# A change to a kernel

A Trainium2 kernel in raw Bass. Each change is traced through the code before it is run; then its result is given, and at the end why.

## The inputs

From the reference program:

~~~python
kernel_name = 'mk_flamingo_gated_d2_seqx_r4_f7f04f'
~~~

The reference program's inputs, by name, type and shape:

~~~text
x: float32 [1, 2048, 256]
ctx_1024: float32 [1, 1601, 256]
mask_BxS2_bf1: bool [1, 1601]
g_xattn: float32 [2]
g_ffn: float32 [2]
L0_xattn_gm: float32 [256]
L0_xattn_bm: float32 [256]
L0_xattn_gl: float32 [256]
L0_xattn_bl: float32 [256]
L0_xattn_Wq: float32 [256, 1024]
L0_xattn_Wk: float32 [256, 1024]
L0_xattn_Wv: float32 [256, 1024]
L0_xattn_Wo: float32 [1024, 256]
L0_ffn_W1: float32 [1024, 256]
L0_ffn_b1: float32 [1024]
L0_ffn_W2: float32 [256, 1024]
L0_ffn_b2: float32 [256]
L0_ffn_scale: float32 []
L1_xattn_Wq: float32 [256, 256]
L1_xattn_bq: float32 [256]
L1_xattn_Wk: float32 [256, 256]
L1_xattn_bk: float32 [256]
L1_xattn_Wv: float32 [256, 256]
L1_xattn_bv: float32 [256]
L1_xattn_Wo: float32 [256, 256]
L1_xattn_bo: float32 [256]
L1_ffn_wqkv: float32 [2, 256, 1536]
L1_ffn_q_scale: float32 [2, 64]
L1_ffn_k_scale: float32 [2, 64]
L1_ffn_wo: float32 [2, 512, 256]
L1_ffn_ln_g: float32 [2, 256]
L1_ffn_ln_b: float32 [2, 256]
L1_ffn_w1: float32 [2, 256, 1364]
L1_ffn_b1: float32 [2, 1364]
L1_ffn_w2: float32 [2, 682, 256]
L1_ffn_b2: float32 [2, 256]
~~~

## The kernel

This version passes the check below. Parts that the changes do not touch are left out, as marked.

~~~python
import numpy as np
import concourse.bass as bass
from concourse import mybir
from contextlib import ExitStack
fp32 = mybir.dt.float32
fp16 = mybir.dt.float16
bf16 = mybir.dt.bfloat16
int32 = mybir.dt.int32
ALU = mybir.AluOpType
ACT = mybir.ActivationFunctionType
AX = mybir.AxisListType
P = 128
S, D = 2048, 256
CTX = 1601
ST = S // P
CT = -(-CTX // P)
CLAST = CTX - (CT - 1) * P
DK = D // P
EPS = 1e-5
BANK = 512
# ... lines 21 to 34 left out
    return engine.scalar_tensor_tensor(out=lo, in0=x, scalar=FF_SCALE, in1=hi, op0=ALU.mult, op1=ALU.subtract)
# ... lines 36 to 51 left out
class Memory:
    def __init__(self, nc, ctx):
        self.nc, self.ctx, self.sems, self.free = nc, ctx, {}, []
        self.X = self.sbuf("X", [P, ST, D])
        self.ident = self.sbuf("ident", [P, P])
        self.gate = self.sbuf("gate", [P, 4])
        self.mean = self.sbuf("mean", [P, ST])
        self.rstd = self.sbuf("rstd", [P, ST])
        self.PS = ctx.enter_context(nc.psum_tensor("PS", [P, 8, BANK], fp32))
    def sbuf(self, name, shape, dtype=fp32):
        return self.ctx.enter_context(self.nc.sbuf_tensor(name, shape, dtype))
    def sem(self, name):
        self.sems[name] = self.free.pop() if self.free else self.ctx.enter_context(self.nc.semaphore(name))
        return self.sems[name]
    def give_back(self, prefix, sp):
        ended = [self.sems.pop(name) for name in list(self.sems) if name.startswith(prefix)]
        for sem in ended:
            sp.sem_clear(sem)
        self.free += ended
def token_statistics(nc, m, name, src, T, twice=False, sems=None, loads=None):
    sems = sems or name
    with ExitStack() as own:
        sb = lambda n, s, d=fp32: own.enter_context(nc.sbuf_tensor(f"{name}_{n}", s, d))
        stats = sb("stats", [P, T, 6])
        work = sb("work", [P, 8, T])
        mean, rstd = m.mean[:, 0:T], m.rstd[:, 0:T]
        stats_done, step = m.sem(f"{sems}_stats"), m.sem(f"{sems}_step")
        root_wanted, root_done = m.sem(f"{sems}_rootw"), m.sem(f"{sems}_root")
# ... lines 80 to 82 left out
                def _(sp):
                    loads(sp)
# ... lines 85 to 92 left out
                def chain(ins):
                    done[0] += 1
                    ins.then_inc(step, 1)
                    dve.wait_ge(step, done[0])
# ... lines 97 to 120 left out
            def _(act):
                nc.scalar.preload_act_table(ACT.Sqrt)
                for i in range(2 if twice else 1):
                    act.wait_ge(root_wanted, i + 1)
                    nc.scalar.activation(work[:, 7, :], work[:, 6, :], ACT.Sqrt).then_inc(root_done, 1)
def layernorm_transposed(nc, m, name, src, dst, dst0, groups, affine=None, twice=False, sems=None, loads=None):
# ... lines 127 to 129 left out
        staged = [own.enter_context(nc.sbuf_tensor(f"{name}_staged{i}", [P, 4, D], fp32)) for i in range(2)]
        normed, transposed, moved = m.sem(f"{sems}_normed"), m.sem(f"{sems}_tr"), m.sem(f"{sems}_mv")
# ... lines 132 to 166 left out
        for s, (c0, n) in enumerate(spans):
# ... lines 168 to 179 left out
        last = nc.vector.tensor_copy(r, m.PS[a:a + 1, 0:4, :].rearrange("p b c -> p (b c)"))
    last.then_inc(reduced, 1)
def context_attention(nc, m, x_d, ident_d, gates_d, ctx_d, mask_d, valid_d, aux_k_d, aux_q_d, affines_d, wq_d, wk_d, wv_d, wo_d):
    with ExitStack() as own:
        sb = lambda n, s, d=fp32: own.enter_context(nc.sbuf_tensor(f"a_{n}", s, d))
# ... lines 185 to 190 left out
        K_hi, K_lo = ([sb(f"K_{part}{e}", [P, KEYS], fp16) for e in range(2)] for part in ("hi", "lo"))
        Q_hi, Q_lo = ([sb(f"Q_{part}{e}", [P, S], fp16) for e in range(2)] for part in ("hi", "lo"))
        V = [sb(f"V{e}", [P, KT, P]) for e in range(2)]
        probs = [sb(f"probs{i}", [P, 2 * BANK]) for i in range(4)]
        prob_sums = [sb(f"prob_sums{i}", [P, 2 * BANK]) for i in range(2)]
        ones = sb("ones", [P, AD])
        wqkv = [sb(f"w{n}", [P, DK, P]) for n in "qkv"]
        w_hi, w_lo = ([sb(f"w{n}_{part}", [P, DK, P], fp16) for n in "qkv"] for part in ("hi", "lo"))
        W_SCALE = 64.0
        wo = sb("wo", [P, D])
# ... lines 201 to 206 left out
        squares = [[sb(f"squares{j}{i}", [P, BANK], bf16) for i in range(4)] for j in range(2)]
        head_ones = sb("head_ones", [P, 32], bf16)
        peaks, top, bound = sb("peaks", [P, 3]), sb("top", [1, 3]), sb("bound", [1, 1])
# ... lines 210 to 212 left out
        stats = [sb(f"stats{i}", [P, n, 6]) for i, n in enumerate((CT, ST))]
        work = [sb(f"work{i}", [P, 8, n]) for i, n in enumerate((CT, ST))]
        means = [(sb("ctx_mean", [P, CT]), sb("ctx_rstd", [P, CT])), (m.mean, m.rstd)]
        ctx_tile = lambda t: probs[t // 4][:, t % 4 * D:(t % 4 + 1) * D]
        staged = prob_sums
        NKU, NQU, NVU = -(-KEYS // BANK), S // BANK, -(-KT // 4)
        UNITS, NORMS = NKU + NQU + NVU, NKU + NQU
        CHUNKS = S // BANK
        STEPS = CHUNKS * KT
        MIXES = ST // 2
        SCALE = AD ** -0.5
# ... lines 224 to 249 left out
        projected, split_hi, unit_free = (m.sem(f"a_{n}") for n in ("projected", "hi", "unit_free"))
# ... lines 251 to 258 left out
        squared, normed, peaked, peaks_turned, topped, bounded = (
            m.sem(f"a_{n}") for n in ("squared", "normed", "peaked", "peaks_turned", "topped", "bounded"))
# ... lines 261 to 266 left out
        stats_done, ln_step, root_wanted, root_done = (m.sem(f"a_{n}") for n in ("stats", "ln_step", "root_wanted", "root_done"))
        ln_staged, ln_turned, ln_moved, ln_split = (m.sem(f"a_{n}") for n in ("ln_staged", "ln_turned", "ln_moved", "ln_split"))
        GROUPS = [(0, range(4 * g, min(4 * g + 4, CT)), 4 * g * P) for g in range(-(-CT // 4))]
# ... lines 270 to 284 left out
        with nc.Block() as block:
# ... lines 286 to 658 left out
            def _(dve):
                steps = [0]
                def chain(ins):
                    steps[0] += 1
                    ins.then_inc(ln_step, 1)
                    dve.wait_ge(ln_step, steps[0])
                def statistics(kind, tiles):
                    for t in tiles:
                        x = m.X[:, t, :] if kind else ctx_tile(t)
                        nc.vector.bn_stats(stats[kind][:, t, :], x).then_inc(stats_done, 1)
# ... lines 669 to 912 left out
                    for j in (2 * half_chunk, 2 * half_chunk + 1):
                        invert(PAIRS - 1, CHUNKS - 1, j)
                    scale_half(half_chunk)
                for u, bank in enumerate(LAST_MIX_BANKS):
# ... lines 917 to 923 stand in the diff
        sb = lambda n, s, d=fp32: own.enter_context(nc.sbuf_tensor(f"b_{n}", s, d))
        W1T, W2T = sb("W1T", [P, DK, H]), sb("W2T", [P, HT, D])
        b1, b2, scale = sb("b1", [P, HT]), sb("b2", [P, 2, D]), sb("scale", [P, 1])
        stats, work = sb("stats", [P, ST, 6]), sb("work", [P, 8, ST])
        staged = [sb(f"staged{i}", [P, 4, D]) for i in range(2)]
# ... lines 929 to 932 left out
        hidden_hi, hidden_lo = ([sb(f"hidden_{part}{i}", [P, HT, BANK], fp16) for i in range(2)] for part in ("hi", "lo"))
        W1_hi, W2_hi, yT_hi = sb("W1_hi", [P, DK, H], fp16), sb("W2_hi", [P, HT, D], fp16), sb("yT_hi", [P, DK, S], fp16)
        W1_lo, W2_lo, yT_lo = sb("W1_lo", [P, DK, H], fp16), sb("W2_lo", [P, HT, D], fp16), sb("yT_lo", [P, DK, S], fp16)
        out_b = [sb(f"out{i}", [P, BANK]) for i in range(2)]
        w1_in, w2_in, scaled = (m.sem(f"b_{n}") for n in ("w1_in", "w2_in", "scaled"))
        loaded, first_done, pairs_in = m.sem("b_loaded"), m.sem("b_first"), m.sem("b_pairs")
        stats_done, ln_step, root_wanted, root_done = (m.sem(f"b_{n}") for n in ("stats", "ln_step", "root_wanted", "root_done"))
        staged_done, turned, moved = (m.sem(f"b_{n}") for n in ("staged", "turned", "moved"))
        blocked, outer, updated = (m.sem(f"b_{n}") for n in ("blocked", "outer", "updated"))
        up, acted, down, biased, added = (m.sem(f"b_{n}") for n in ("up", "acted", "down", "biased", "added"))
# ... lines 943 to 945 left out
        with nc.Block() as block:
            @block.sync
            def _(sp):
                sp.dma_start(W1T[:], w1_d).then_inc(w1_in, 16)
                sp.dma_start(W2T[:], w2_d).then_inc(w2_in, 16)
                sp.dma_start(b1[:], b1_d).then_inc(loaded, 16)
                sp.dma_start(b2[:], b2_d.partition_broadcast(P)).then_inc(loaded, 16)
# ... lines 953 to 958 stand in the diff
                pool.wait_ge(w_hi, 1)
                for t in range(HT):
                    cols = slice(t * P, (t + 1) * P)
                    take_lo(nc.gpsimd, W1_lo[:, :, cols], W1T[:, :, cols], W1_hi[:, :, cols]).then_inc(w_split, 1)
                pool.wait_ge(w_hi, 2)
                take_lo(nc.gpsimd, W2_lo[:], W2T[:], W2_hi[:]).then_inc(w_split, 1)
            @block.tensor
            def _(pe):
                def turn_group(g):
                    pe.wait_ge(staged_done, g + 1)
                    if g >= 2:
                        pe.wait_ge(moved, g - 1)
                    for k in range(DK):
                        for j in range(4):
                            last = nc.tensor.transpose(m.PS[:, LN_BANK + 2 * (g % 2) + k, j * P:(j + 1) * P],
                                                       staged[g % 2][:, j, k * P:(k + 1) * P], m.ident[:])
# ... lines 975 to 990 left out
                def raise_tiles(c, tiles):
                    pe.wait_ge(y_split, c + 1)
                    for t in tiles:
                        pe.wait_ge(w_split, t + 1)
                        if c * HT + t >= 4:
                            pe.wait_ge(acted, c * HT + (t - 3))
# ... lines 997 to 1055 left out
                def chain(ins):
                    steps[0] += 1
                    ins.then_inc(ln_step, 1)
                    dve.wait_ge(ln_step, steps[0])
# ... lines 1060 to 1161 left out
CH_HEADS, CH_D = 16, 16
GROUP = 4
LH, LD = 8, 64
INNER = LH * LD
# ... lines 1166 to 1168 left out
    def __init__(self, nc, m, sources):
        self.nc, self.sources = nc, sources
        self.hi, self.lo = m.sbuf("qkv_hi", [P, DK, 3 * INNER], fp16), m.sbuf("qkv_lo", [P, DK, 3 * INNER], fp16)
        self.s = {n: m.sem(f"d_{n}") for n in self.SIGNALS}
    def load(self, sp, raw, l):
        sp.dma_start(raw[:], self.sources[l]).then_inc(self.s["w_in"], 16)
# ... lines 1175 to 1177 left out
        for k, cols in self.PIECES:
            x = raw[:, k, cols]
            nc.gpsimd.tensor_scalar(x, x, FF_SCALE, None, ALU.mult).then_inc(s["qkv_scaled"], 1)
        for i, (k, cols) in enumerate(self.PIECES):
            pool.wait_ge(s["qkv_scaled"], l * n + i + 1)
            take_hi(nc.gpsimd, self.hi[:, k, cols], raw[:, k, cols]).then_inc(s["qkv_hi"], 1)
        for i, (k, cols) in enumerate(self.PIECES):
            pool.wait_ge(s["qkv_hi"], l * n + i + 1)
            take_lo(nc.gpsimd, self.lo[:, k, cols], raw[:, k, cols], self.hi[:, k, cols]).then_inc(s["qkv_split"], 1)
def add_projected(nc, m, name, src, w, bias, gate):
    with ExitStack() as own:
        sb = lambda n, s, d=fp32: own.enter_context(nc.sbuf_tensor(f"{name}_{n}", s, d))
# ... lines 1190 to 1193 left out
        with nc.Block() as block:
# ... lines 1195 to 1212 left out
            def _(act):
                for g in range(ST // 4):
                    for k in range(DK):
                        act.wait_ge(turned, 2 * g + k + 1)
                        nc.scalar.activation(srcT[:, k, g * BANK:(g + 1) * BANK], m.PS[:, 2 * g + k, :],
                                             ACT.Copy).then_inc(moved, 1)
            @block.vector
            def _(dve):
                for u in range(ST // 2):
                    dve.wait_ge(mixed, u + 1)
                    if u >= 2:
                        dve.wait_ge(added, u - 1)
                    nc.vector.tensor_tensor(biased_sum[u % 2][:], m.PS[:, u, :], bias, ALU.add).then_inc(biased, 1)
                    dve.wait_ge(biased, u + 1)
# ... lines 1227 to 1233 stand in the diff
        wo, bo = sb("wo", [P, DK, D]), sb("bo", [P, 2, D])
        attended = sb("attended", [P, ST, D])
        bound = sb("bound", [1, 1])
        with ExitStack() as inner:
            si = lambda n, s, d=fp32: inner.enter_context(nc.sbuf_tensor(f"c_{n}", s, d))
            V = si("V", [P, CT, CH_HEADS, 32])
            xT = si("xT", [P, DK, S])
            Kop = [si(f"Kop{i}", [P, CTX], fp16) for i in range(2)]
            Qop = [si(f"Qop{i}", [P, S], fp16) for i in range(2)]
            MAX_ROWS, OPERANDS = (32, 96), 12 * 16
            rows_in, ops_in = m.sem("c_rows_in"), [m.sem(f"c_ops_in{i}") for i in range(2)]
            def load_k(sp, h):
                row = 16 * (h % 8)
                for r, part in ((0, 0), (16, 1), (48, 0)):
                    for half in range(2):
                        sp.dma_start(Kop[h % 2][64 * half + r:64 * half + r + 16, :],
                                     k_parts[part][row:row + 16, h // 8, :]).then_inc(ops_in[h % 2], 16)
            def load_q(sp, h):
                row = 16 * (h % 8)
                for r, part in ((0, 0), (16, 0), (48, 1)):
                    for half in range(2):
                        sp.dma_start(Qop[h % 2][64 * half + r:64 * half + r + 16, :],
# ... lines 1256 to 1344 stand in the diff
                                                    start=True, stop=True)
# ... lines 1346 to 1396 stand in the diff
            TURN_AT = 1
            STEP_BANKS = [(0, 2, 6)[n % 3] for n in range(2 * TILES - 1)] + [2]
            EXPED_FOR = {0: -3, 1: 0, 2: -1, 2 * TILES - 1: 2 * TILES - 2}
            partial, negated = si("partial", [P, 1, 2, ST]), si("negated", [P, ST])
            qkv_raw = si("qkv_raw", [P, DK, 3 * INNER])
            spans = [(0, CTX)]
            MAX_SCORED, MAX_REDUCED = ST * len(spans) + 1, ST * len(spans) + 2
            row_cleared, max_scored, max_reduced = (m.sem(f"c_{n}") for n in ("row_cleared", "max_scored", "max_reduced"))
            scored, exped, applied, copied = (m.sem(f"c_{n}") for n in ("scored", "exped", "applied", "copied"))
            turned, inverted, normed, values_in = (m.sem(f"c_{n}") for n in ("turned", "inverted", "normed", "values_in"))
            krows = lambda t: P if t % CT < CT - 1 else CLAST
            with nc.Block() as block:
                @block.sync
                def _(sp):
                    pw.load(sp, qkv_raw, 0)
                    for h in range(2, CH_HEADS):
                        sp.wait_ge(applied, (h - 1) * CT)
                        load_k(sp, h)
                        load_q(sp, h)
                @block.gpsimd
                def _(pool):
                    pw.split(pool, qkv_raw, 0)
                @block.tensor
                def _(pe):
                    bits = pe.value_load(bound[0:1, 0:1].bitcast(int32))
                    def maxima(e, base):
# ... lines 1423 to 1430 left out
                        for row in MAX_ROWS:
                            for t in range(ST):
                                last = nc.tensor.matmul(m.PS[row:row + 1, t // 4, (t % 4) * P:(t % 4 + 1) * P],
                                                        negated[:, t:t + 1], m.ident[:], start=True, stop=True,
                                                        tile_position=(0, row))
# ... lines 1436 to 1564 left out
GT = -(-HID // P)
DEPTH = 2
V_RING, K_RING, Z_RING = 6, 4, 3
ROOTS_FIRST, NORM_STEPS, SQUARE_CLIP = 3, 5, (1e-12 * FF_SCALE) ** 2
# ... lines 1569 to 1578 left out
    def __init__(self, sb):
        self.tables, self.scales = sb("tables", [P, 2, ST, 2, LD]), sb("scales", [P, 2, 2, LD])
        self.masks, self.wo = sb("masks", [P, 2, 2 * P]), sb("wo", [P, 4, D])
        self.w1_hi, self.w1_lo = sb("w1_hi", [P, DK, 2, GT, P], fp16), sb("w1_lo", [P, DK, 2, GT, P], fp16)
        self.w2_hi, self.w2_lo = sb("w2_hi", [P, GT, D], fp16), sb("w2_lo", [P, GT, D], fp16)
        self.raw = [sb(f"raw{i}", [P, BANK]) for i in range(RAW)]
        self.b1, self.b2, self.aff = sb("b1", [P, 2, GT]), sb("b2", [P, 2, D]), sb("aff", [P, 2, DK])
# ... lines 1586 to 1591 left out
    for dst, src in ((wm.b1, w["b1"]), (wm.b2, w["b2"].partition_broadcast(P)), (wm.aff, w["aff"])):
# ... lines 1593 to 1606 left out
        sb = lambda n, sh, d=fp32: own.enter_context(nc.sbuf_tensor(f"{name}_{n}", sh, d))
        tables, scales, masks, wo = wm.tables, wm.scales, wm.masks, wm.wo
        qkv = pw.hi, pw.lo
        zw = [sb(f"zw{i}", [P, 2 * (P + 2)]) for i in range(Z_RING)]
        zw_hi, zw_lo = ([sb(f"zw_{part}{i}", [P, DK, P], fp16) for i in range(Z_RING)] for part in ("hi", "lo"))
        kT, qT, V = sb("kT", [P, 4, K_RING, P]), sb("qT", [P, 4, P]), sb("V", [P, V_RING, LH, LD])
        squares = sb("squares", [P, 16, LD])
# ... lines 1614 to 1616 left out
        kept = sb("kept", [P, 16, LD])
        norms, minus_half = sb("norms", [P, 6, 16]), sb("minus_half", [P, 16])
        scores, probs = sb("scores", [P, LH, 2 * P]), sb("probs", [P, LH, 2 * P])
# ... lines 1620 to 1630 left out
            def _(sp):
                load_ffn(sp, wm, w, l, s)
# ... lines 1633 to 1654 left out
                def project(bank, w, c):
                    cols = slice(c * BANK, (c + 1) * BANK)
                    hi, lo = zw_hi[w % Z_RING], zw_lo[w % Z_RING]
                    for k in range(DK):
                        last = split_matmul(nc, bank, (hi[:, k, :], lo[:, k, :]), (qkv[0][:, k, cols], qkv[1][:, k, cols]),
                                            k == 0, k == DK - 1)
                    return last
# ... lines 1662 to 2053 left out
    def __init__(self, nc, m, sb, Z, shift, wm, s):
        self.nc, self.m, self.Z, self.shift, self.wm, self.s = nc, m, Z, shift, wm, s
        self.shifted = [sb(f"shifted{i}", [P, 4, D]) for i in range(2)]
        self.stats, self.work = sb("stats", [P, 4, 6]), sb("work", [P, 8, 4])
        self.mean, self.rstd = sb("mean", [P, 4]), sb("rstd", [P, 4])
        self.hT = sb("hT", [P, DK, BANK])
        self.hT_hi, self.hT_lo = ([sb(f"hT_{part}{i}", [P, DK, BANK], fp16) for i in range(2)] for part in ("hi", "lo"))
        self.steps = 0
# ... lines 2062 to 2069 left out
        nc, bank = self.nc, self.m.PS[:, self.SHIFT_BANKS[c], :]
# ... lines 2071 to 2106 left out
    def chain(self, dve, ins):
        self.steps += 1
        ins.then_inc(self.s["step"], 1)
        dve.wait_ge(self.s["step"], self.steps)
    def statistics(self, dve, l, c):
        nc, stats, work = self.nc, self.stats, self.work
# ... lines 2113 to 2117 left out
        me, mo, qe, qo = stats[:, :, 1], stats[:, :, 4], stats[:, :, 2], stats[:, :, 5]
# ... lines 2119 to 2125 left out
        self.chain(dve, nc.vector.scalar_tensor_tensor(out=work[:, 5, :], in0=work[:, 2, :], scalar=1.0 / D,
                                                       in1=work[:, 3, :], op0=ALU.mult, op1=ALU.add))
        nc.vector.tensor_tensor(work[:, 6, :], work[:, 4, :], work[:, 5, :], ALU.add).then_inc(self.s["root_wanted"], 1)
    def stage(self, dve, l, c):
        nc = self.nc
        dve.wait_ge(self.s["root_done"], l * CH + c + 1)
        self.chain(dve, nc.vector.reciprocal(self.rstd[:], self.work[:, 7, :]))
        for j in range(4):
            x = self.shifted[c % 2][:, j, :]
            last = nc.vector.tensor_scalar(x, x, self.mean[:, j:j + 1], self.rstd[:, j:j + 1], ALU.subtract, ALU.mult)
        last.then_inc(self.s["staged"], 1)
# ... lines 2137 to 2146 left out
        sb = lambda n, sh, d=fp32: own.enter_context(nc.sbuf_tensor(f"{name}_{n}", sh, d))
# ... lines 2148 to 2151 left out
        hidden_hi, hidden_lo = ([sb(f"hidden_{part}{i}", [P, GT, BANK], fp16) for i in range(2)] for part in ("hi", "lo"))
# ... lines 2153 to 2161 left out
            def _(sp):
                if after_it:
                    pw.load(sp, qkv_raw, l + 1)
                    load_attention(sp, wm, tables, after_it, s)
            @block.gpsimd
            def _(pool):
                if after_it:
                    pw.split(pool, qkv_raw, l + 1)
                for c in range(2, CH):
                    tn.copy_first_half(pool, l, c)
# ... lines 2172 to 2281 left out
def local_transformer(nc, m, tables, layers, pw, out_d):
    s = {n: m.sem(f"d_{n}") for n in ATTENTION_SIGNALS + FFN_SIGNALS}
    with ExitStack() as own:
        sb = lambda n, sh, d=fp32: own.enter_context(nc.sbuf_tensor(f"d_{n}", sh, d))
# ... lines 2286 to 2288 left out
        def loads(sp):
            load_attention(sp, wm, tables, layers[0], s)
# ... lines 2291 to 2294 left out
            def _(dve):
                for t in range(ST):
                    nc.vector.tensor_scalar(Z[:, t, :], m.X[:, t, :], m.mean[:, t:t + 1], m.rstd[:, t:t + 1],
                                            ALU.subtract, ALU.mult)
            @block.gpsimd
            def _(pool):
                nc.gpsimd.memset(shift[:], 0.0).then_inc(shift_cleared, 1)
                pool.wait_ge(shift_cleared, 1)
                nc.gpsimd.tensor_copy(shift[:, 0, 1:P], m.ident[:, 0:P - 1])
                nc.gpsimd.tensor_copy(shift[:, 1, 0:1], m.ident[:, P - 1:P])
# ... lines 2305 to 2309 left out
        with nc.Block() as block:
            @block.vector
            def _(dve):
                for c in range(4):
                    x = m.X[:, 4 * c:4 * c + 4, :].rearrange("p t d -> p (t d)")
                    nc.vector.scalar_tensor_tensor(out=x, in0=Z[:, 4 * c:4 * c + 4, :].rearrange("p t d -> p (t d)"),
                                                   scalar=m.gate[:, 3:4], in1=x, op0=ALU.mult,
                                                   op1=ALU.add).then_inc(mixed_in, 1)
            @block.sync
            def _(sp):
                for c in range(4):
                    sp.wait_ge(mixed_in, c + 1)
                    sp.dma_start(out_d[4 * c * P:4 * (c + 1) * P, :].rearrange("(t p) d -> p t d", p=P),
                                 m.X[:, 4 * c:4 * c + 4, :]).then_inc(stored, 16)
                sp.wait_ge(stored, 64)
LAYER_INPUTS = ("wqkv", "scales", "wo", "w1", "b1", "w2", "b2", "aff")
def flamingo_blocks(nc, d):
    q_parts = [nc.dram_tensor(f"q_part{i}", (P, DK, S), fp16, kind="Internal").ap() for i in range(2)]
    k_parts = [nc.dram_tensor(f"k_part{i}", (P, DK, CTX), fp16, kind="Internal").ap() for i in range(2)]
    layers = [{n: d[f"l1f_{n}{l}"] for n in LAYER_INPUTS} for l in range(DEPTH)]
    with ExitStack() as ctx:
# ... lines 2331 to 2340 stand in the diff
    half = np.arange(0, LD, 2, dtype=f)
    inv_freq = (f(1.0) / f(10000.0) ** (half / f(LD))).astype(f)
    pos = np.arange(S, dtype=f)
    angle = np.tile((pos[:, None] * inv_freq[None, :]).astype(f), 2)
    base = ((half + f(0.4 * LD)) / f(1.4 * LD)).astype(f)
    power = ((pos - S // 2) / f(P // 2)).astype(f)
    scale = np.tile((base[None, :] ** power[:, None]).astype(f), 2)
    cos, sin = np.cos(angle), np.sin(angle) * np.repeat(np.array([-1, 1], f), LD // 2)
    table = np.stack([np.stack([8 * cos * scale, cos / scale], 1), np.stack([8 * sin * scale, sin / scale], 1)])
# ... lines 2350 to 2358 left out
def lay_out(a):
    rows = lambda w, n: w.reshape(n, P, -1).transpose(1, 0, 2)
# ... lines 2361 to 2407 left out
~~~

## The check

Each version is built for the chip and then run in the instruction-level simulator with its race detector on. The run must end, and the outputs must be finite and agree with the reference within bounds. A version can fail by a data race, a semaphore race, a deadlock, NaN or inf, wrong values, a read of memory that it has not written, or a refusal by the build. The simulator fills memory that was never written with NaN and refuses most reads of bytes that still belong to an earlier tile.

## Change 1, to the kernel above

~~~diff
--- before.py
+++ after.py
@@ -917,7 +917,7 @@
                     add(PAIRS - 1, u, bank)
 H = 1024
 HT = H // P
-def lora_ffn(nc, m, w1_d, b1_d, w2_d, b2_d, scale_d):
+def lora_ffn(nc, m, w1_d, b1_d, w2_d, b2_d, scale_d, prefetch):
     CH = S // BANK
     PAIRED = 8
     with ExitStack() as own:
@@ -953,6 +953,7 @@
                 sp.dma_start(scale[:], scale_d.partition_broadcast(P)).then_inc(loaded, 16)
                 sp.wait_ge(first_done, 1)
                 sp.dma_start(pairs[:], first[1:2 * PAIRED + 1, :]).then_inc(pairs_in, 16)
+                prefetch(sp)
                 m.give_back("a_", sp)
             @block.gpsimd
             def _(pool):
@@ -1227,7 +1228,22 @@
                     x = m.X[:, 2 * u:2 * u + 2, :].rearrange("p t d -> p (t d)")
                     nc.vector.scalar_tensor_tensor(out=x, in0=biased_sum[u % 2][:], scalar=gate, in1=x,
                                                    op0=ALU.mult, op1=ALU.add).then_inc(added, 1)
-def narrow_attention(nc, m, rows_d, ctxT_d, wq_d, wk_d, wv_d, wo_d, bqk_d, bv_d, bo_d, q_parts, k_parts, pw):
+class ContextInputs:
+    def __init__(self, nc, m, own, sources):
+        sb = lambda n, s: own.enter_context(nc.sbuf_tensor(f"c_{n}", s, fp32))
+        self.sources = sources
+        self.cT, self.w = sb("cT", [P, DK * CTX]), sb("wqkv", [P, 3, DK, D])
+        self.bqk, self.bv = sb("bqk", [P, 2, 2]), sb("bv", [P, D])
+        self.loaded = m.sem("c_loaded")
+        self.LOADED = 6 * 16
+    def load(self, sp):
+        ctxT_d, wq_d, wk_d, wv_d, bqk_d, bv_d = self.sources
+        sp.dma_start(self.cT[:].rearrange("p (k n) -> p k n", k=DK), ctxT_d).then_inc(self.loaded, 16)
+        for i, w_d in enumerate((wq_d, wk_d, wv_d)):
+            sp.dma_start(self.w[:, i], w_d).then_inc(self.loaded, 16)
+        sp.dma_start(self.bqk[:], bqk_d).then_inc(self.loaded, 16)
+        sp.dma_start(self.bv[:], bv_d.partition_broadcast(P)).then_inc(self.loaded, 16)
+def narrow_attention(nc, m, ci, rows_d, wo_d, bo_d, q_parts, k_parts, pw):
     SCALE = CH_D ** -0.5
     with ExitStack() as own:
         sb = lambda n, s, d=fp32: own.enter_context(nc.sbuf_tensor(f"c_{n}", s, d))
@@ -1256,89 +1272,121 @@
                                      q_parts[part][row:row + 16, h // 8, :]).then_inc(ops_in[h % 2], 16)
             with ExitStack() as proj:
                 sp_ = lambda n, s, d=fp32: proj.enter_context(nc.sbuf_tensor(f"c_{n}", s, d))
-                cT = sp_("cT", [P, DK, CTX])
-                w = [sp_(f"w{n}", [P, DK, D]) for n in "qkv"]
-                bqk, bv = sp_("bqk", [P, 2, 2]), sp_("bv", [P, D])
-                full = [sp_("q", [P, 2, S]), sp_("k", [P, 2, CTX])]
+                cT, w, bqk, bv = ci.cT[:].rearrange("p (k n) -> p k n", k=DK), ci.w, ci.bqk, ci.bv
                 hi = [sp_("qh", [P, 2, S], fp16), sp_("kh", [P, 2, CTX], fp16)]
                 lo = [sp_("ql", [P, 2, S], fp16), sp_("kl", [P, 2, CTX], fp16)]
-                loaded, kept_q, kept_k = m.sem("c_loaded"), m.sem("c_kept_q"), m.sem("c_kept_k")
-                def loads(sp):
-                    sp.dma_start(cT[:], ctxT_d).then_inc(loaded, 16)
-                    for w_sb, w_dram in zip(w, (wq_d, wk_d, wv_d)):
-                        sp.dma_start(w_sb[:], w_dram).then_inc(loaded, 16)
-                    sp.dma_start(wo[:], wo_d).then_inc(loaded, 16)
-                    sp.dma_start(bqk[:], bqk_d).then_inc(loaded, 16)
-                    sp.dma_start(bv[:], bv_d.partition_broadcast(P)).then_inc(loaded, 16)
-                    sp.dma_start(bo[:], bo_d.partition_broadcast(P)).then_inc(loaded, 16)
-                    for i in range(2):
-                        for row in MAX_ROWS:
-                            sp.dma_start(Kop[i][row:row + 16, :], rows_d[0, :, 0:CTX]).then_inc(rows_in, 16)
-                            sp.dma_start(Qop[i][row:row + 16, :], rows_d[1, :, :]).then_inc(rows_in, 16)
-                layernorm_transposed(nc, m, "c_ln", m.X, xT, 0, 4, loads=loads)
-                projected, acted, split_hi, used = (m.sem(f"c_{n}") for n in ("projected", "acted", "hi", "used"))
-                vcleared = m.sem("c_vcleared")
-                units = [(qk, j, c0, min(BANK, n - c0)) for qk, n in ((1, CTX), (0, S)) for j in range(2)
-                         for c0 in range(0, n, BANK)]
-                NU = len(units)
-                NV = -(-CT // 2)
-                RING = 6
                 squares = [sp_("q_squares", [P, 2, S], bf16), sp_("k_squares", [P, 2, CTX], bf16)]
                 head_ones = sp_("head_ones", [P, 2, 32], bf16)
                 peaks, top = sp_("peaks", [P, 2]), sp_("top", [1, 2])
-                squared, normed, peaked, peaks_turned, topped = (
-                    m.sem(f"c_{n}") for n in ("squared", "lengths", "peaked", "peaks_turned", "topped"))
-                ones_set = m.sem("c_ones_set")
+                stats, work = sp_("stats", [P, ST, 6]), sp_("work", [P, 8, ST])
+                staged = [sp_(f"staged{i}", [P, 4, D]) for i in range(2)]
+                kept_q, kept_k, out_in = m.sem("c_kept_q"), m.sem("c_kept_k"), m.sem("c_out_in")
+                projected, acted, squared, low_done = (m.sem(f"c_{n}") for n in ("projected", "acted", "squared", "low"))
+                v_projected, v_taken = m.sem("c_v_projected"), m.sem("c_v_taken")
+                normed, peaked, peaks_turned, topped = (
+                    m.sem(f"c_{n}") for n in ("lengths", "peaked", "peaks_turned", "topped"))
+                ones_set, v_cleared, wq_scaled, bq_scaled = (
+                    m.sem(f"c_{n}") for n in ("ones_set", "v_cleared", "wq_scaled", "bq_scaled"))
+                stats_done, ln_step, root_wanted, root_done = (
+                    m.sem(f"c_{n}") for n in ("stats", "ln_step", "root_wanted", "root_done"))
+                staged_done, x_turned, x_moved = (m.sem(f"c_{n}") for n in ("staged", "x_turned", "x_moved"))
+                K_UNITS = [(1, j, c0, min(BANK, CTX - c0)) for j in range(2) for c0 in range(0, CTX, BANK)]
+                Q_UNITS = [(0, j, c0, BANK) for c0 in range(0, S, BANK) for j in range(2)]
+                units = K_UNITS + Q_UNITS
+                NK, NU, NV = len(K_UNITS), len(units), -(-CT // 2)
+                RING, TURN_BANK, LENGTHS_AT = 4, 4, 2
                 with nc.Block() as block:
                     @block.sync
                     def _(sp):
-                        for qk, n_used in ((1, NU // 2), (0, NU)):
-                            sp.wait_ge(used, n_used)
-                            parts = k_parts if qk else q_parts
-                            sp.dma_start(parts[0], hi[qk][:]).then_inc(kept_q if qk == 0 else kept_k, 16)
-                            sp.dma_start(parts[1], lo[qk][:]).then_inc(kept_q if qk == 0 else kept_k, 16)
-                            if qk:
-                                sp.wait_ge(kept_k, 32)
-                                load_k(sp, 0)
-                                load_k(sp, 1)
-                        sp.wait_ge(kept_q, 32)
-                        load_q(sp, 0)
-                        load_q(sp, 1)
+                        for i in range(2):
+                            for row in MAX_ROWS:
+                                sp.dma_start(Kop[i][row:row + 16, :], rows_d[0, :, 0:CTX]).then_inc(rows_in, 16)
+                                sp.dma_start(Qop[i][row:row + 16, :], rows_d[1, :, :]).then_inc(rows_in, 16)
+                        sp.dma_start(wo[:], wo_d).then_inc(out_in, 16)
+                        sp.dma_start(bo[:], bo_d.partition_broadcast(P)).then_inc(out_in, 16)
+                        for qk, n_done in ((1, NK), (0, NU)):
+                            sp.wait_ge(low_done, n_done)
+                            parts, kept = (k_parts, kept_k) if qk else (q_parts, kept_q)
+                            sp.dma_start(parts[0], hi[qk][:]).then_inc(kept, 16)
+                            sp.dma_start(parts[1], lo[qk][:]).then_inc(kept, 16)
+                            sp.wait_ge(kept, 32)
+                            for h in range(2):
+                                if qk:
+                                    load_k(sp, h)
+                                else:
+                                    load_q(sp, h)
+                        sp.wait_ge(out_in, 32)
+                    @block.gpsimd
+                    def _(pool):
+                        pool.wait_ge(ci.loaded, ci.LOADED)
+                        nc.gpsimd.tensor_scalar(w[:, 0], w[:, 0], SCALE, None, ALU.mult).then_inc(wq_scaled, 1)
+                        nc.gpsimd.memset(head_ones[:], 0.0).then_inc(v_cleared, 1)
+                        nc.gpsimd.memset(V[:], 0.0).then_inc(v_cleared, 1)
+                        pool.wait_ge(v_cleared, 2)
+                        nc.gpsimd.memset(V[:, :, :, CH_D:CH_D + 1], 1.0).then_inc(v_cleared, 1)
                     @block.tensor
                     def _(pe):
-                        pe.wait_ge(loaded, 128)
-                        for u, (qk, j, c0, n) in enumerate(units):
-                            if u >= RING:
-                                pe.wait_ge(acted, u - RING + 1)
-                            src = cT if qk else xT
+                        def project(us):
+                            for u in us:
+                                qk, j, c0, n = units[u]
+                                if qk == 0:
+                                    pe.wait_ge(x_moved, c0 // BANK + 1)
+                                    pe.wait_ge(wq_scaled, 1)
+                                if u >= RING:
+                                    pe.wait_ge(low_done, u - RING + 1)
+                                src = cT if qk else xT
+                                for k in range(DK):
+                                    last = nc.tensor.matmul(m.PS[:, u % RING, 0:n], w[:, qk, k, j * P:(j + 1) * P],
+                                                            src[:, k, c0:c0 + n], start=(k == 0), stop=(k == DK - 1))
+                                last.then_inc(projected, 1)
+                        def turn_group(g):
+                            pe.wait_ge(staged_done, g + 1)
+                            if g >= 2:
+                                pe.wait_ge(x_moved, g - 1)
                             for k in range(DK):
-                                last = nc.tensor.matmul(m.PS[:, u % RING, 0:n], w[qk][:, k, j * P:(j + 1) * P],
-                                                        src[:, k, c0:c0 + n], start=(k == 0), stop=(k == DK - 1))
-                            last.then_inc(projected, 1)
-                        for v in range(NV):
-                            u = NU + v
-                            pe.wait_ge(acted, min(u - RING + 1, NU))
-                            if u - RING >= NU:
-                                pe.wait_ge(used, u - RING + 1)
-                            if v == 2:
-                                pe.wait_ge(ones_set, 1)
-                                pe.wait_ge(squared, NU)
-                                for qk, n in ((1, CTX), (0, S)):
-                                    for c in range(4):
-                                        c0 = min(c * BANK, n - BANK)
-                                        for j in range(2):
-                                            last = nc.tensor.matmul(
-                                                m.PS[32 * c:32 * c + 32, 7 - qk, :], head_ones[:, j, :],
-                                                squares[qk][:, j, c0:c0 + BANK], start=(j == 0), stop=(j == 1),
-                                                tile_position=(0, 32 * c))
-                                last.then_inc(normed, 1)
+                                for j in range(4):
+                                    last = nc.tensor.transpose(m.PS[:, TURN_BANK + 2 * (g % 2) + k, j * P:(j + 1) * P],
+                                                               staged[g % 2][:, j, k * P:(k + 1) * P], m.ident[:])
+                            last.then_inc(x_turned, 1)
+                        def lengths():
+                            pe.wait_ge(ones_set, 1)
+                            pe.wait_ge(squared, NU)
+                            pe.wait_ge(x_moved, 4)
+                            for qk, n in ((1, CTX), (0, S)):
+                                for c in range(4):
+                                    c0 = min(c * BANK, n - BANK)
+                                    for j in range(2):
+                                        last = nc.tensor.matmul(
+                                            m.PS[32 * c:32 * c + 32, 7 - qk, :], head_ones[:, j, :],
+                                            squares[qk][:, j, c0:c0 + BANK], start=(j == 0), stop=(j == 1),
+                                            tile_position=(0, 32 * c))
+                            last.then_inc(normed, 1)
+                        def values(v):
+                            bank = (NU + v) % RING
+                            if v < RING:
+                                pe.wait_ge(low_done, NU + v - RING + 1)
+                            else:
+                                pe.wait_ge(v_taken, v - RING + 1)
                             for t in range(2 * v, min(2 * v + 2, CT)):
                                 rows = P if t < CT - 1 else CLAST
                                 for k in range(DK):
-                                    last = nc.tensor.matmul(m.PS[0:rows, u % RING, (t % 2) * D:(t % 2 + 1) * D],
-                                                            cT[:, k, t * P:t * P + rows], w[2][:, k, :],
+                                    last = nc.tensor.matmul(m.PS[0:rows, bank, (t % 2) * D:(t % 2 + 1) * D],
+                                                            cT[:, k, t * P:t * P + rows], w[:, 2, k, :],
                                                             start=(k == 0), stop=(k == DK - 1))
-                            last.then_inc(projected, 1)
+                            last.then_inc(v_projected, 1)
+                        pe.wait_ge(ci.loaded, ci.LOADED)
+                        project(range(0, NK - 2))
+                        turn_group(0)
+                        project(range(NK - 2, NK))
+                        turn_group(1)
+                        for g in range(4):
+                            project(range(NK + 2 * g, NK + 2 * g + 2))
+                            if g + 2 < 4:
+                                turn_group(g + 2)
+                        for v in range(NV):
+                            if v == LENGTHS_AT:
+                                lengths()
+                            values(v)
                         pe.wait_ge(peaked, 1)
                         for c in range(2):
                             last = nc.tensor.matmul(m.PS[0:1, 6, c * P:(c + 1) * P], peaks[:, c:c + 1], m.ident[:],
@@ -1346,51 +1394,114 @@
                         last.then_inc(peaks_turned, 1)
                     @block.scalar
                     def _(act):
-                        act.wait_ge(loaded, 128)
-                        for u, (qk, j, c0, n) in enumerate(units):
-                            act.wait_ge(projected, u + 1)
-                            if u == NU // 2:
-                                act.wait_ge(vcleared, 3)
-                            for dst, func, sem in ((squares, ACT.Square, squared), (full, ACT.Identity, acted)):
-                                nc.scalar.activation(dst[qk][:, j, c0:c0 + n], m.PS[:, u % RING, 0:n], func,
-                                                     bias=bqk[:, qk, j:j + 1], scale=1.0 if qk else SCALE).then_inc(sem, 1)
+                        def take(us):
+                            for u in us:
+                                qk, j, c0, n = units[u]
+                                act.wait_ge(projected, u + 1)
+                                if u == NK:
+                                    act.wait_ge(bq_scaled, 1)
+                                nc.scalar.activation(hi[qk][:, j, c0:c0 + n], m.PS[:, u % RING, 0:n], ACT.Identity,
+                                                     bias=bqk[:, qk, j:j + 1]).then_inc(acted, 1)
+                                act.wait_ge(acted, u + 1)
+                                nc.scalar.activation(squares[qk][:, j, c0:c0 + n], hi[qk][:, j, c0:c0 + n],
+                                                     ACT.Square).then_inc(squared, 1)
+                        def move_group(g):
+                            act.wait_ge(x_turned, g + 1)
+                            for k in range(DK):
+                                last = nc.scalar.activation(xT[:, k, g * BANK:(g + 1) * BANK],
+                                                            m.PS[:, TURN_BANK + 2 * (g % 2) + k, :], ACT.Copy)
+                            last.then_inc(x_moved, 1)
+                        nc.scalar.preload_act_table(ACT.Sqrt)
+                        act.wait_ge(ci.loaded, ci.LOADED)
+                        take(range(0, 3))
+                        act.wait_ge(root_wanted, 1)
+                        nc.scalar.activation(work[:, 7, :], work[:, 6, :], ACT.Sqrt).then_inc(root_done, 1)
+                        nc.scalar.preload_act_table(ACT.Exp)
+                        take(range(3, NK - 2))
+                        move_group(0)
+                        take(range(NK - 2, NK))
+                        move_group(1)
+                        for g in range(4):
+                            take(range(NK + 2 * g, NK + 2 * g + 2))
+                            if g + 2 < 4:
+                                move_group(g + 2)
                     @block.vector
                     def _(dve):
-                        nc.vector.memset(V[:], 0.0)
-                        nc.vector.memset(head_ones[:], 0.0).then_inc(vcleared, 1)
-                        dve.wait_ge(vcleared, 1)
-                        nc.vector.memset(V[:, :, :, CH_D:CH_D + 1], 1.0).then_inc(vcleared, 1)
+                        steps = [0]
+                        def chain(ins):
+                            steps[0] += 1
+                            ins.then_inc(ln_step, 1)
+                            dve.wait_ge(ln_step, steps[0])
+                        def statistics():
+                            for t in range(ST):
+                                nc.vector.bn_stats(stats[:, t, :], m.X[:, t, :]).then_inc(stats_done, 1)
+                            dve.wait_ge(stats_done, ST)
+                            me, mo, qe, qo = stats[:, :, 1], stats[:, :, 4], stats[:, :, 2], stats[:, :, 5]
+                            nc.vector.tensor_tensor(work[:, 0, :], me, mo, ALU.add)
+                            nc.vector.tensor_tensor(work[:, 1, :], me, mo, ALU.subtract)
+                            nc.vector.tensor_tensor(work[:, 2, :], qe, qo, ALU.add)
+                            chain(nc.vector.memset(work[:, 3, :], EPS))
+                            nc.vector.tensor_scalar(m.mean[:], work[:, 0, :], 0.5, None, ALU.mult)
+                            nc.vector.scalar_tensor_tensor(out=work[:, 4, :], in0=work[:, 1, :], scalar=0.25,
+                                                           in1=work[:, 1, :], op0=ALU.mult, op1=ALU.mult)
+                            chain(nc.vector.scalar_tensor_tensor(out=work[:, 5, :], in0=work[:, 2, :], scalar=1.0 / D,
+                                                                 in1=work[:, 3, :], op0=ALU.mult, op1=ALU.add))
+                            nc.vector.tensor_tensor(work[:, 6, :], work[:, 4, :], work[:, 5, :],
+                                                    ALU.add).then_inc(root_wanted, 1)
+                        def low(us):
+                            for u in us:
+                                qk, j, c0, n = units[u]
+                                dve.wait_ge(acted, u + 1)
+                                nc.vector.scalar_tensor_tensor(
+                                    out=lo[qk][:, j, c0:c0 + n], in0=m.PS[:, u % RING, 0:n], scalar=bqk[:, qk, j:j + 1],
+                                    in1=hi[qk][:, j, c0:c0 + n], op0=ALU.add, op1=ALU.subtract).then_inc(low_done, 1)
+                        def stage(g):
+                            if g >= 2:
+                                dve.wait_ge(x_turned, g - 1)
+                            for j in range(4):
+                                t = g * 4 + j
+                                last = nc.vector.tensor_scalar(staged[g % 2][:, j, :], m.X[:, t, :], m.mean[:, t:t + 1],
+                                                               m.rstd[:, t:t + 1], ALU.subtract, ALU.mult)
+                            last.then_inc(staged_done, 1)
+                        statistics()
+                        low(range(0, 3))
+                        dve.wait_ge(root_done, 1)
+                        chain(nc.vector.reciprocal(m.rstd[:], work[:, 7, :]))
+                        stage(0)
+                        low(range(3, NK - 2))
+                        stage(1)
+                        low(range(NK - 2, NK))
+                        nc.vector.tensor_scalar(bqk[:, 0, :], bqk[:, 0, :], SCALE, None, ALU.mult).then_inc(bq_scaled, 1)
+                        stage(2)
+                        dve.wait_ge(bq_scaled, 1)
+                        low(range(NK, NK + 2))
+                        stage(3)
+                        low(range(NK + 2, NU))
+                        dve.wait_ge(v_cleared, 3)
                         for j in range(2):
                             last = nc.vector.tensor_reduce(head_ones[:, j, 8 * j:8 * j + 8],
                                                            m.ident[:].rearrange("p (h d) -> p h d", d=CH_D), AX.X, ALU.max)
                         last.then_inc(ones_set, 1)
-                        dve.wait_ge(loaded, 128)
-                        nc.vector.tensor_scalar(bqk[:, 0, :], bqk[:, 0, :], SCALE, None, ALU.mult).then_inc(vcleared, 1)
-                        for u, (qk, j, c0, n) in enumerate(units):
-                            cols = slice(c0, c0 + n)
-                            dve.wait_ge(acted, u + 1)
-                            nc.vector.tensor_copy(hi[qk][:, j, cols], full[qk][:, j, cols]).then_inc(split_hi, 1)
-                            dve.wait_ge(split_hi, u + 1)
-                            nc.vector.tensor_tensor(lo[qk][:, j, cols], full[qk][:, j, cols], hi[qk][:, j, cols],
-                                                    ALU.subtract).then_inc(used, 1)
                         for v in range(NV):
-                            dve.wait_ge(projected, NU + v + 1)
+                            dve.wait_ge(v_projected, v + 1)
                             for t in range(2 * v, min(2 * v + 2, CT)):
                                 rows = P if t < CT - 1 else CLAST
                                 ps = m.PS[0:rows, (NU + v) % RING, (t % 2) * D:(t % 2 + 1) * D]
                                 last = nc.vector.tensor_tensor(
                                     V[0:rows, t, :, 0:CH_D], ps.rearrange("p (h d) -> p h d", d=CH_D),
                                     bv[0:rows, :].rearrange("p (h d) -> p h d", d=CH_D), ALU.add)
-                            last.then_inc(used, 1)
-                        dve.wait_ge(normed, 1)
-                        nc.vector.tensor_reduce(peaks[:], m.PS[:, 6:8, :], AX.X, ALU.max).then_inc(peaked, 1)
+                            last.then_inc(v_taken, 1)
+                            if v == LENGTHS_AT + 1:
+                                dve.wait_ge(normed, 1)
+                                nc.vector.tensor_reduce(peaks[:], m.PS[:, 6:8, :], AX.X, ALU.max).then_inc(peaked, 1)
                         dve.wait_ge(peaks_turned, 1)
                         nc.vector.tensor_reduce(top[:], m.PS[0:1, 6, 0:2 * P].rearrange("p (c n) -> p c n", n=P),
                                                 AX.X, ALU.max).then_inc(topped, 1)
                         dve.wait_ge(topped, 1)
                         nc.vector.tensor_tensor(bound[:], top[:, 0:1], top[:, 1:2], ALU.mult)
             Vh = [si(f"Vh{i}", [P, CT, 32]) for i in range(2)]
-            probs = [si(f"probs{i}", [P, 2 * BANK]) for i in range(4)]
+            probs = [ci.cT[:, i * 2 * BANK:(i + 1) * 2 * BANK] for i in range(3)]
+            probs.append(ci.w[:, 0:2].rearrange("p i k d -> p (i k d)"))
             outT = [si(f"outT{i}", [P, BANK]) for i in range(2)]
             inverse = [si(f"inverse{i}", [P, 4, 4]) for i in range(2)]
             TILES = 2 * CT
@@ -2331,10 +2442,11 @@
         m = Memory(nc, ctx)
         context_attention(nc, m, d["x"], d["ident"], d["gates"], d["ctx"], d["mask"], d["valid"], d["aux_k"], d["aux_q"],
                           d["l0x_aff"], d["l0x_wq"], d["l0x_wk"], d["l0x_wv"], d["l0x_wo"])
-        lora_ffn(nc, m, d["l0f_w1"], d["l0f_b1"], d["l0f_w2"], d["l0f_b2"], d["l0f_scale"])
         pw = ProjectionWeights(nc, m, [w["wqkv"] for w in layers])
-        narrow_attention(nc, m, d["op_rows"], d["ctxT"], d["l1x_wq"], d["l1x_wk"], d["l1x_wv"], d["l1x_wo"],
-                         d["l1x_bqk"], d["l1x_bv"], d["l1x_bo"], q_parts, k_parts, pw)
+        with ExitStack() as early:
+            ci = ContextInputs(nc, m, early, [d[n] for n in ("ctxT", "l1x_wq", "l1x_wk", "l1x_wv", "l1x_bqk", "l1x_bv")])
+            lora_ffn(nc, m, d["l0f_w1"], d["l0f_b1"], d["l0f_w2"], d["l0f_b2"], d["l0f_scale"], ci.load)
+            narrow_attention(nc, m, ci, d["op_rows"], d["l1x_wo"], d["l1x_bo"], q_parts, k_parts, pw)
         local_transformer(nc, m, dict(rotary=d["rotary"], masks=d["masks"]), layers, pw, d["out"])
 def rotary_tables():
     f = np.float32
~~~

### Trace

1. The hunks in order.
 - `lora_ffn` gains `prefetch`, called on the sync queue after the `pairs` load and before `give_back("a_", sp)`.
 - `ContextInputs` is new: cT, wqkv, bqk, bv and the semaphore c_loaded, with six DMAs.
 - In `narrow_attention` the layernorm and the projections become one block. Ring banks are 0-3, transposes use banks 4-7, lengths use 6 and 7. `full` goes, and pool does the memsets and the wq scaling.
 - `probs` becomes views of ci.cT and ci.w.
 - In `flamingo_blocks`, `pw` and `ci` are now created before `lora_ffn`.

2. Sizes. CT=13, CLAST=65. K_UNITS has c0 = 0, 512, 1024, 1536 for two j, so NK=8, with widths 512, 512, 512, 65. Q_UNITS has 8, so NU=16. NV=7. Q order is c0 outer: units 8,9 use columns 0-511, 10,11 use 512-1023, 14,15 the last group.

3. Prefetch. Could c_loaded be cleared by `give_back`? It matches only names starting with "a_"; c_loaded does not. Could it share a semaphore still in use? `m.sem` takes from `free` or creates one, and a_ names reach `free` only when `give_back` runs, after ci exists. `LOADED = 6*16 = 96` counts cT, three weights, bqk, bv. Full count awaited, so no partial-count hazard. The DMA destinations are ci's own tiles, untouched by `lora_ffn`.

4. Who waits on c_loaded? Pool, PE and ACT do directly. DVE reads bqk in `low` after `acted`, which ACT issues after its own wait; DVE reads bv after `v_projected`, from a PE that waited. All ordered.

5. Space. ci is 12808+6144+16+1024 = 19992 bytes and pw two times 6144, so `lora_ffn` grows by about 32 KB. Its printed tiles come to about 97 KB and Memory's to about 17 KB; lines 929-932 are left out, so the total cannot be formed. They would have to hold over 60 KB to overflow. The projection stage of `narrow_attention`: ci and pw 32 KB, fixed tiles about 78 KB, stage tiles about 53 KB, Memory 17 KB, near 180 KB. That fits within about 208 KiB. Semaphores held in `lora_ffn` grow by c_loaded and pw's signals; the total is unseen.

6. The ring. PE unit u≥4 waits `low_done, u - 3`: unit 4 writes bank 0 after low of unit 0; unit 15 writes bank 3 after low of unit 11. DVE's low waited `acted, u + 1`, so ACT's PSUM read is finished too. ACT and DVE read a given bank one after the other through `acted`. Squares read `hi` in SBUF after `act.wait_ge(acted, u + 1)`, leaving no unordered PSUM reader.

7. Transposes. Group 0 uses banks 4,5, group 1 uses 6,7, group 2 reuses 4,5 after x_moved≥1, group 3 uses 6,7 after x_moved≥2. `staged[0]` is rewritten by stage(2) after x_turned≥1, and `staged[1]` by stage(3) after x_turned≥2. Both the WAR on SBUF and that on PSUM close.

8. Deadlock, run by hand.
 - PE: units 0-3 free; 4 and 5 need low 0 and 1. DVE does statistics, then low 0-2; ACT takes 0-2, then waits root_wanted, posted before any low. The Sqrt frees DVE's root_done.
 - DVE stage(0), low 3-5; ACT takes 3-5, which PE has projected without any staged wait. PE turn 0 sees staged_done 1; ACT move 0 follows take 5.
 - PE units 6,7 need low_done 3,4. DVE stage(1) has no wait, then low 6,7 after ACT takes them. Turn 1 and move 1 follow.
 - PE unit 8 needs x_moved 1, low_done 5, wq_scaled. ACT take 8 needs bq_scaled, issued right after low 7. DVE stage(2) needs only x_turned 1.
 - PE turn 2 needs staged_done 3, already possible before low 8. Units 10,11 need x_moved 2 and low_done 7,8. Turn 3 needs stage(3), which follows low 9 and x_turned 2; ACT took 9 before move 2. Units 12,13 need x_moved 3, units 14,15 x_moved 4.
 - No cycle appears.

9. Values and lengths. Bank is (16+v)%4 = v%4. v=0 waits low_done 13 (unit 12, bank 0); v=3 waits 16; v=4 waits v_taken 1; v=6 waits 3. Lengths run before v=2 and want squared 16, x_moved 4, ones_set; DVE posts ones_set before its values loop. At v=3 DVE waits `normed`, already issued by PE ahead of v_projected 4. PE's peak transpose writes bank 6 after `peaked`, and DVE reads it after `peaks_turned`. Within one value bank two groups with `start` use disjoint columns and run in sequence; as the Trainium skill's PSUM page says, `first_mm` clears bits and not data, so the finished first half survives.

10. Does the scaling stay right? Pool multiplies w[:,0] by 0.25, PE waits wq_scaled before Q units; K units read w[:,1]. DVE scales bqk[:,0] after the K lows, which use bqk[:,1]; it waits bq_scaled before low 8, and ACT waits at u==NK. hi = fp16(PS+b), lo = PS+b−hi: the same split as through `full`. Squares now come from hi, off by about 2^-11, below bf16's own rounding.

11. Legality of `low`: in0 in PSUM, in1 fp16 in SBUF, pointer scalar bqk fp32, output fp16 in SBUF. Only one tensor input is in PSUM, which the Trainium skill's PSUM page permits VectorE. Pool touches only SBUF.

12. V and head_ones. Pool clears both, waits v_cleared 2, writes the ones column, posts 3; DVE waits 3 before its reduces and V writes. V's rows past 65 in tile 12 stay zero. Statistics: `dve.wait_ge(stats_done, ST)` and the chains separate writers from dependants; rstd is chained before stage(0).

13. The removed `loaded, 128` covered wo and bo as well; now out_in counts 32 and SP waits it at the end of the block. Row loads still post eight increments to rows_in, and Kop/Qop rows 32-47 and 96-111 do not overlap load_k's and load_q's. Operand loads wait 32 on kept_k or kept_q, after low_done 8 and 16; twelve DMAs per buffer still match OPERANDS. The waits on rows_in are in left-out lines.

14. `probs`: three slices reach column 3072 of 3202, and ci.w[:,0:2] is 2·2·256 = 1024 columns, contiguous. cT and w are last read by PE in the earlier block. Shapes equal the old [P, 1024]. Using code indexes them as before; its lines are partly unseen, but an access pattern slices like a tensor.

15. Allocation nesting: pw enters ctx, then `early`, then `lora_ffn`'s own, closed before `narrow_attention`. The order is last in, first out. The new tile names do not repeat a printed one.

16. Weighing: every printed wait closes, with the unseen space and semaphore totals in `lora_ffn` the remaining doubt. The riskiest new access is the ring write after two PSUM readers, closed by `pe.wait_ge(low_done, u - RING + 1)`. The forecast is that the version will pass.

Verdict before the run: it passes the check (chance of passing: 82 in 100).

### Result

The version passed the check. It also gave the right result on a Trainium2 chip.

## Why change 1 passed

A near version failed with a data race:

~~~text
PsumBankConflict: PSUM bank conflict (core 0): DVE READ(PS) and the earlier Activation READ(PS) both use PSUM bank 0, partitions 0-31, and nothing orders them: the earlier instruction is Activation instruction #1235 and engine DVE is only synchronized with Activation instructions through #1234.
Prior Instruction I-67176 : ACT Activation out=[dt.bfloat16@c_k_squares_set:[[3202, 128], [1, 512]]] in=[dt.float32@PS_set:[[4096, 128], [1, 512]], dt.float32@c_bqk_set+2:[[4, 128], [1, 1]], 1, 0] func=ActivationFunctionType.Square  update:S[a_aux_done]++1
[cut]
~~~

From that version to this one:

~~~diff
--- before.py
+++ after.py
@@ -1335,5 +1335,4 @@
                                 if u >= RING:
                                     pe.wait_ge(low_done, u - RING + 1)
-                                    pe.wait_ge(squared, u - RING + 1)
                                 src = cT if qk else xT
                                 for k in range(DK):
@@ -1367,5 +1366,4 @@
                             if v < RING:
                                 pe.wait_ge(low_done, NU + v - RING + 1)
-                                pe.wait_ge(squared, NU + v - RING + 1)
                             else:
                                 pe.wait_ge(v_taken, v - RING + 1)
@@ -1403,7 +1401,9 @@
                                 if u == NK:
                                     act.wait_ge(bq_scaled, 1)
-                                for dst, func, sem in ((hi, ACT.Identity, acted), (squares, ACT.Square, squared)):
-                                    nc.scalar.activation(dst[qk][:, j, c0:c0 + n], m.PS[:, u % RING, 0:n], func,
-                                                         bias=bqk[:, qk, j:j + 1]).then_inc(sem, 1)
+                                nc.scalar.activation(hi[qk][:, j, c0:c0 + n], m.PS[:, u % RING, 0:n], ACT.Identity,
+                                                     bias=bqk[:, qk, j:j + 1]).then_inc(acted, 1)
+                                act.wait_ge(acted, u + 1)
+                                nc.scalar.activation(squares[qk][:, j, c0:c0 + n], hi[qk][:, j, c0:c0 + n],
+                                                     ACT.Square).then_inc(squared, 1)
                         def move_group(g):
                             act.wait_ge(x_turned, g + 1)
~~~

The easiest place to break is the ring bank that ACT and DVE both read. ACT fills `hi` from `m.PS[:, u % RING, 0:n]`, and `low` reads the same bank after `dve.wait_ge(acted, u + 1)`. That order covers all of ACT's reads only because the second activation takes `hi[qk][:, j, c0:c0 + n]`, in SBUF, after `act.wait_ge(acted, u + 1)`.

In the near version the Square also read PSUM and raised only `squared`, while `low` waited on `acted`. The message's prior instruction is Activation #1235, a Square into `c_k_squares_set` at offset 0 with bias `c_bqk_set+2`, so unit 0 in bank 0. DVE was synchronized only through #1234, likely the Identity that raised `acted`. The DVE reader is likely `low`.

The PE's waits on `squared` in that version held back bank reuse, not DVE. With Square off PSUM they are no longer needed: `low_done` follows `low`, which follows `acted`, so both readers are finished before unit u+4 writes.

The deciding rule, that two engines may not touch one bank and quadrant unordered even when both read, comes from the message, and the Trainium skill's PSUM page agrees. Trace and code agree on the other waits.

The trace in hindsight. Step 6 decided it: Square reads `hi`, so `acted` and `low_done` cover every PSUM reader of the projection units in the ring. One statement is false. Step 12: "V's rows past 65 in tile 12 stay zero"; the pool writes 1.0 to column 16 of every head on all 128 partitions, so only the other columns stay zero there. `krows` limits that tile to 65 rows, though its uses are mostly left out. Steps 5, 13 and 14 rested partly on left-out lines: space and semaphore totals, `rows_in` waits and the use of `probs`. The pass settles that the build found room and that the simulator saw no fault there; the chip's result was right too. The near version on a chip: not run.

To carry over. When two engines read one PSUM bank and quadrant, check that what the second waits on covers the first engine's last read there, since read against read also conflicts. Moving a later read to an SBUF copy, behind a wait on that copy, removes the conflict.
